# A change to a kernel

A Trainium2 kernel in raw Bass. Each change is traced through the code before it is run; then its result is given, and at the end why.

## The inputs

From the reference program:

~~~python
kernel_name = 'mk_seq_preln_d1_jaxref_r4_a9ee1f'
~~~

The reference program's inputs, by name, type and shape:

~~~text
L0_attn_x: float32 [2, 4096, 256]
L0_attn_Wq: float32 [256, 256]
L0_attn_Wk: float32 [256, 256]
L0_attn_Wv: float32 [256, 256]
L0_attn_Wo: float32 [256, 256]
L0_attn_lambda_q1: float32 [16]
L0_attn_lambda_k1: float32 [16]
L0_attn_lambda_q2: float32 [16]
L0_attn_lambda_k2: float32 [16]
L0_attn_ln_w: float32 [32]
L0_attn_ln_b: float32 [32]
L0_ffn_w_gate: float32 [256, 8]
L0_ffn_c_fc: float32 [8, 256, 768]
L0_ffn_c_proj: float32 [8, 384, 256]
~~~

## The kernel

This version passes the check below. Parts that the changes do not touch are left out, as marked.

~~~python
import math
import concourse.bass as bass
from concourse import mybir
from contextlib import ExitStack
P = 128
E = 256
H = 8
D = 16
DV = 2 * D
CAP = 1024
NEXP = 8
FF = 384
EPS_LN = 1e-5
EPS_RMS = 1e-8
LAMBDA_INIT = 0.8 - 0.6 * math.exp(-0.3 * 12)
SCORE_SCALE = 1.0 / D ** 0.25
COL_EXP, COL_W, COL_TOK, ROW = E, E + 2, E + 4, E + 8
OUT_OF_TABLE = float(1 << 20)
LN_EXP_SET = 6
# ... lines 20 to 28 stand in the diff
F32R = mybir.dt.float32r
BF16 = mybir.dt.bfloat16
I32 = mybir.dt.int32
U32 = mybir.dt.uint32
ALU = mybir.AluOpType
ACT = mybir.ActivationFunctionType
AX_X = mybir.AxisListType.X
def build_block(nc, x, wq, wk, wv, wo, lq1, lk1, lq2, lk2, ln_w, ln_b, w_gate, c_fc, c_proj, out):
    NTOK = x.shape[0] * x.shape[1]
    NT = NTOK // P
    NG = NT // GROUP
# ... lines 40 to 45 left out
    with ExitStack() as ctx:
# ... lines 47 to 50 left out
        def sem(name):
            return ctx.enter_context(nc.semaphore(name))
        two = range(2)
        ident = sb("ident", [P, P])
        tri = sb("tri", [P, P], BF16)
        ones = sb("ones", [P, P], BF16)
        eiota = sb("eiota", [P, NEXP])
        x_ring = sb("x_ring", [P, RING, XW])
        NHT = FF // P
        w1 = [sb(f"w1{b}", [P, 2, 2 * FF]) for b in two]
        w2 = [sb(f"w2{b}", [P, NHT, E]) for b in two]
        w1_hi, w1_lo = ([sb(f"w1_{part}{b}", [P, 2, 2 * FF], F32R) for b in two] for part in ("hi", "lo"))
        w2_hi, w2_lo = ([sb(f"w2_{part}{b}", [P, NHT, E], F32R) for b in two] for part in ("hi", "lo"))
        e_hit = [sb(f"e_hit{b}", [P, CB, 2]) for b in two]
        e_w2 = [sb(f"e_w2{b}", [P, CB, 2]) for b in two]
        e_w = [sb(f"e_w{b}", [P, CB]) for b in two]
        e_tok = [sb(f"e_tok{b}", [P, CB], I32) for b in two]
        with ExitStack() as first:
            def one(name, shape, dt=F32):
                return sb(name, shape, dt, first)
            def pair(name, shape, dt=F32):
                return [one(f"{name}{b}", shape, dt) for b in two]
            w_raw = one("w_raw", [P, 2, 3 * E + NEXP])
            wqkv = one("wqkv", [P, 2, 3 * E + AUX])
# ... lines 75 to 86 left out
            lam_in = one("lam_in", [P, 2, 2, D])
            lam_prod = one("lam_prod", [P, 2, D])
            lam_sum = one("lam_sum", [P, 2])
            lam_exp = one("lam_exp", [P, 2])
            neg_lam = one("neg_lam", [P, 1])
# ... lines 92 to 96 left out
            stat = one("stat", [P, RING, 2])
            stat_ln = one("stat_ln", [P, RING, 2])
            rstd = one("rstd", [P, RING, 2])
            rstd_sq = one("rstd_sq", [P, RING])
            neg_mr = one("neg_mr", [P, RING])
# ... lines 102 to 116 stand in the diff
            aT_ln = pair("aT_ln", [P, 2 * P])
            aT_rms = pair("aT_rms", [P, 2 * P])
# ... lines 119 to 135 stand in the diff
        silu = [sb(f"silu{b}", [P, CB * P]) for b in two]
        hidden = [sb(f"hidden{b}", [P, CB * P]) for b in two]
        y_sb = [sb(f"y_sb{b}", [P, CB, E]) for b in two]
        bank_t = pb("bank_t", [P, 4, P])
        bank_s = pb("bank_s", [P, 4, P])
        bank_qk = [pb(f"bank_qk{b}", [P, 2, E]) for b in two]
# ... lines 142 to 147 stand in the diff
                [bank_v[:, :], bank_a[0][:, :]]]
        p2_y = [bank_wo, bank_a[1]]
        x_loaded = [sem(f"x_loaded{c}") for c in range(4)]
        wqkv_loaded, w_loaded, wo_loaded = sem("wqkv_loaded"), sem("w_loaded"), sem("wo_loaded")
        consts, pool_chain = sem("consts"), sem("pool_chain")
        lam_chain, lam_ready, bias_chain = sem("lam_chain"), sem("lam_ready"), sem("bias_chain")
        filled = sem("filled")
        means_done, weights_centred, qk_means_used = sem("means_done"), sem("weights_centred"), sem("qk_means_used")
        wo_transposed, woT_copied, gate_folded, gate_copied, bias_done, bias_ready = (
            sem(n) for n in "wo_transposed woT_copied gate_folded gate_copied bias_done bias_ready".split())
        x_transposed, xT_copied, qk_done, v_done, k_copied, aux_copied, v_copied = (
# ... lines 159 to 168 stand in the diff
            sem(n) for n in "glog_ready gmax_ready gsub_ready gexp_done gsum_ready gtop_ready grec_ready gidx_ready".split())
        gweights_ready, gexperts_ready, gtokens_ready, ghot_ready, gmask_ready, gcount_ready, before_ready, pos_ready = (
            sem(n) for n in "gweights_ready gexperts_ready gtokens_ready ghot_ready gmask_ready gcount_ready before_ready pos_ready".split())
        over_ready, slot8_ready, sel_ready, slotf_ready, slot_ready = (
            sem(n) for n in "over_ready slot8_ready sel_ready slotf_ready slot_ready".split())
        scattered = [sem(f"scattered{r}") for r in range(ROWS)]
        x1_stored = sem("x1_stored")
        e_loaded = [sem(f"e_loaded{b}") for b in two]
        xe_loaded = [sem(f"xe_loaded{b}") for b in two]
        w_hi_ready, w_lo_ready = sem("w_hi_ready"), sem("w_lo_ready")
        hit_ready, wsel_ready, wts_ready, toks_ready = sem("hit_ready"), sem("wsel_ready"), sem("wts_ready"), sem("toks_ready")
        xe_transposed, x_hi_ready, x_lo_ready = (
            sem(n) for n in "xe_transposed x_hi_ready x_lo_ready".split())
        h_done, silu_done, gated, h_hi_ready, h_lo_ready = (
            sem(n) for n in "h_done silu_done gated h_hi_ready h_lo_ready".split())
        y_done = sem("y_done")
        y_scaled = sem("y_scaled")
        y_added = [sem(f"y_added{b}") for b in two]
        def past(eng, s, t, back=0, per=1):
            if isinstance(t, int):
                if t - back < 0:
                    return
            eng.wait_ge(s, (t - (back - 1)) * per)
        LAG_MAX = 16
        def row_free(eng, t, r):
            if isinstance(t, int) and t < ROWS:
# ... lines 195 to 199 left out
        def live(i, lag):
            return not isinstance(i, int) or 0 <= i - lag < NT
        def group_step(i, u, q, lag):
            if (u - lag) % GROUP or not live(i, lag):
                return None, None
            return q - lag // GROUP, ((u - lag) // GROUP) % 2
        def upto(eng, s, t, back=0):
            past(eng, s, min(t, NT - 1) if isinstance(t, int) else t, back)
# ... lines 208 to 217 left out
        def chunk_live(m, lag):
            return not isinstance(m, int) or 0 <= m - lag < CHUNKS
        def second_layer_after(m):
            return NHT - 1 if isinstance(m, int) and m == CHUNKS else 0
# ... lines 222 to 226 left out
        def _(sp):
# ... lines 228 to 233 left out
            for j, w in enumerate((wq, wk, wv)):
                sp.dma_start(w_raw[:, :, j * E:(j + 1) * E], w.rearrange("(k p) n -> p k n", p=P)).then_inc(wqkv_loaded, 16)
            sp.dma_start(w_raw[:, :, 3 * E:], w_gate.rearrange("(k p) n -> p k n", p=P)).then_inc(wqkv_loaded, 16)
            load_x(1)
            sp.dma_start(wo_aug[:, :, 0:E], wo.rearrange("(k p) n -> p k n", p=P)).then_inc(wo_loaded, 16)
            for i, v in enumerate((lq1, lk1, lq2, lk2)):
                sp.dma_start(lam_in[:, i // 2, i % 2, :], v.rearrange("(a d) -> a d", a=1).to_broadcast([P, D])).then_inc(w_loaded, 16)
# ... lines 241 to 245 left out
            sp.wait_ge(consts, 2)
# ... lines 247 to 252 left out
            for g in range(NG):
# ... lines 254 to 256 left out
                if g + RING // GROUP < NG:
# ... lines 258 to 263 left out
            def load_chunk(n, b):
# ... lines 265 to 269 left out
                s = src[n] if isinstance(n, int) else src[bass.ds(n, 1)].rearrange("n p b w -> (n p) b w")
# ... lines 271 to 286 left out
        def _(pool):
# ... lines 288 to 293 left out
            chain(pool.memset(ident[:, :], 0.0))
            pool.wait_ge(pool_chain, n)
            chain(pool.affine_select(out=ident[:, :], in_=ident[:, :], compare_op=ALU.not_equal, fill=1.0, base=0,
# ... lines 297 to 300 left out
            chain(pool.memset(wqkv[:, :, 3 * E + NEXP:], -1.0 / E))
            pool.wait_ge(pool_chain, n)
            pool.nop().then_inc(consts, 1)
# ... lines 304 to 313 left out
            for i, (t, step, base) in enumerate(((eiota, 1, 0), (elimit, CAP, CAP))):
# ... lines 315 to 320 left out
            chain(pool.memset(g_before[0][:, :], 0.0))
# ... lines 322 to 327 left out
            pool.nop().then_inc(consts, 1)
            def products(t, b):
                past(pool, w_ready, t)
                past(pool, v_copied, t)
                past(pool, a_summed, t, 2)
                pool.tensor_tensor(
                    v_prod[b][:, :, :].rearrange("p m (n e) -> p m n e", n=H),
                    w_att[b][:, :, :].rearrange("p n m -> p m n").unsqueeze(3).to_broadcast([P, H, H, DV]),
                    v_sb[b][:, :].rearrange("p (m e) -> p m e", m=H).unsqueeze(2).to_broadcast([P, H, H, DV]),
                    ALU.mult).then_inc(multiplied, 1)
            def row_waits(g):
                past(pool, slot_ready, g)
                past(pool, gweights_ready, g)
# ... lines 341 to 343 left out
                if isinstance(g, int) and g == 0:
                    pool.wait_ge(filled, 16 * (NEXP + 1))
            def scatter(r):
                gb, j = r // GROUP, r % GROUP
                for k in range(2):
                    pool.indirect_dma_start(
                        out=table, out_offset=bass.IndirectOffsetOnAxis(ap=g_slot[gb][:, j, k:k + 1], axis=0),
# ... lines 351 to 353 left out
            def step(i, u, q):
                if live(i, 0):
# ... lines 356 to 359 left out
                if live(i, SCATTER):
                    scatter((u - SCATTER) % ROWS)
            run_tiles(pool, step)
            def weights_low(e):
                for k, (w, hi, lo) in enumerate(((w1, w1_hi, w1_lo), (w2, w2_hi, w2_lo))):
# ... lines 365 to 368 left out
                    pool.tensor_tensor(lo[b][:, :, :].rearrange("p k n -> p (k n)"), w[b][:, :, :].rearrange("p k n -> p (k n)"),
                                       hi[b][:, :, :].rearrange("p k n -> p (k n)"), ALU.subtract).then_inc(w_lo_ready, 1)
            def add_chunk(n):
                past(pool, toks_ready, n)
                if n == 0:
                    pool.wait_ge(x1_stored, 16 * NG)
                if n % NCH == 0:
                    for b in two:
                        if n > 0:
                            pool.wait_ge(y_added[b], 16 * CB * (NCH // 2) * (n // NCH))
                for k in range(CB):
                    pool.wait_ge(y_scaled, n * CB + k + 1)
                    pool.indirect_dma_start(
                        out=out, out_offset=bass.IndirectOffsetOnAxis(ap=e_tok[n % 2][:, k:k + 1], axis=0),
                        in_=y_sb[n % 2][:, k, :], in_offset=None, compute_op=ALU.add,
# ... lines 384 to 389 left out
            for b in two:
                pool.wait_ge(y_added[b], 16 * CB * (NCH // 2) * NEXP)
        @block.scalar
        def _(act):
            act.add_instruction(mybir.InstLoadActFuncSet(name=nc.get_next_instruction_name(), ins=[], outs=[], act_func_set_id=LN_EXP_SET))
            act.wait_ge(consts, 1)
# ... lines 396 to 398 left out
            def copy_woT():
                act.wait_ge(wo_transposed, 1)
                nc.scalar.copy(woT[:, :, :].rearrange("p a b -> p (a b)"), bank_a[0][:, :]).then_inc(woT_copied, 1)
            def copy_gate():
                act.wait_ge(gate_folded, 1)
                nc.scalar.copy(wo_aug[:, :, E:], bank_a[1][:, 0:2 * AUX].rearrange("p (k c) -> p k c", k=2)).then_inc(gate_copied, 1)
            def copy_xT(t, b):
                past(act, x_transposed, t)
                past(act, v_done, t, 2)
                nc.scalar.copy(xT[b][:, :, :], bank_t[:, 0:2, :]).then_inc(xT_copied, 1)
            def copy_k(t, b):
                past(act, qk_done, t)
                past(act, qk_multiplied, t, 2)
                nc.scalar.activation(k_sb[b][:, :], bank_qk[b][:, 1, :], ACT.Copy, scale=SCORE_SCALE).then_inc(k_copied, 1)
            def copy_aux(t, u, g):
                past(act, v_done, t)
                past(act, glog_ready, g, RING // GROUP)
                nc.scalar.copy(x_ring[:, u, E:E + AUX], bank_v[:, E:E + AUX]).then_inc(aux_copied, 1)
# ... lines 417 to 424 left out
            def roots(i, s):
                if live(i, 2):
                    past(act, sq1_ready, i - 2)
                if live(i, 9):
                    past(act, sq2_ready, i - 9)
                nc.scalar.activation(stat_ln[:, s, :], stat[:, s, :], ACT.Ln, bias=eps_ln[:, :], scale=1.0 / E).then_inc(stat_log, 1)
                past(act, stat_log, i - 2)
                nc.scalar.activation(rstd_sq[:, s:s + 1], stat_ln[:, s, 0:1], ACT.Exp, scale=-1.0)
                nc.scalar.activation(rstd[:, s, :], stat_ln[:, s, :], ACT.Exp, scale=-0.5).then_inc(rstd_ready, 1)
            def copy_v(t, b, s):
# ... lines 435 to 444 stand in the diff
                nc.scalar.activation(probs[b][:, :, :], s_sub[b][:, :, :], ACT.Exp, scale=rstd_sq[:, s:s + 1]).then_inc(exp_done, 1)
            def square_a(t, b):
                past(act, a_summed, t)
                past(act, ms_done, t, 2)
                nc.scalar.activation(aT_sq[b][:, :], bank_a[b][:, 0:E], ACT.Square).then_inc(a_squared, 1)
# ... lines 450 to 463 left out
            def exp_gate(g, gb):
                past(act, gsub_ready, g)
                past(act, gidx_ready, g, 2)
                past(act, gsum_ready, g, 2)
                nc.scalar.activation(g_exp[gb][:, :, :], g_sub[gb][:, :, :], ACT.Exp).then_inc(gexp_done, 1)
            def step(i, u, q):
# ... lines 470 to 477 stand in the diff
                    copy_xT(i, u % 2)
                if live(i, 10):
                    normalise2(i - 10, (u - 10) % RING, (u - 10) % ROWS, (u - 2) % RING)
                if live(i, 2):
                    copy_aux(i - 2, (u - 2) % RING, q if u % GROUP >= 2 else q - 1)
                    squares1(i - 2, (u - 2) % RING, col)
                if live(i, 3):
                    exp_scores(i - 3, (u - 3) % 2, (u - 2) % RING)
                if live(i, 2) or live(i, 9):
                    roots(i, col)
                if live(i, 1):
                    copy_k(i - 1, (u - 1) % 2)
                if isinstance(i, int) and i == 1:
                    lambda_exps()
                if isinstance(i, int) and i == 3:
                    copy_woT()
                if isinstance(i, int) and i == 4:
                    copy_gate()
                if live(i, 2):
                    copy_v(i - 2, u % 2, col)
                if live(i, 6):
# ... lines 499 to 502 left out
                if live(i, 5):
                    square_a(i - 5, (u - 5) % 2)
            run_tiles(act, step)
            def weights_high(e, b):
# ... lines 507 to 509 left out
                nc.scalar.copy(w1_hi[b][:, :, :], w1[b][:, :, :]).then_inc(w_hi_ready, 1)
                past(act, y_done, e, 2, NCH * 2)
                nc.scalar.copy(w2_hi[b][:, :, :], w2[b][:, :, :]).then_inc(w_hi_ready, 1)
            def input_high(n, b):
                past(act, h_done, n, 2, NHT)
                past(act, x_lo_ready, n, 2, 2)
                for k in range(2):
                    act.wait_ge(xe_transposed, n * 2 + k + 1)
                    nc.scalar.copy(x_hi[b][:, k, :], p2_xT[k]).then_inc(x_hi_ready, 1)
# ... lines 519 to 522 left out
            def hidden_high(n, b, j, q):
# ... lines 524 to 527 left out
                nc.scalar.copy(h_hi[b][:, j, :], hidden[q][:, :]).then_inc(h_hi_ready, 1)
            def scale_output(n, b):
                act.wait_ge(wts_ready, n + 1)
                if not isinstance(n, int) or n >= 2:
# ... lines 532 to 552 left out
        def _(pe):
            pe.wait_ge(consts, 1)
            def weight_means():
                pe.wait_ge(wqkv_loaded, 16 * 4)
                for k in range(2):
                    last = nc.tensor.matmul(bank_qk[0][:, :, :].rearrange("p a e -> p (a e)"), mean_w[:, :], w_raw[:, k, 0:2 * E],
                                            start=(k == 0), stop=(k == 1))
                last.then_inc(means_done, 1)
                for k in range(2):
                    last = nc.tensor.matmul(bank_v[:, 0:E + NEXP], mean_w[:, :], w_raw[:, k, 2 * E:], start=(k == 0), stop=(k == 1))
                last.then_inc(means_done, 1)
            def transpose_wo():
                pe.wait_ge(wo_loaded, 16)
                for j in range(2):
                    for k in range(2):
                        last = nc.tensor.transpose(bank_a[0][:, j * E + k * P:j * E + (k + 1) * P], wo_aug[:, k, j * P:(j + 1) * P], ident[:, :])
                last.then_inc(wo_transposed, 1)
            def fold_gate():
                pe.wait_ge(woT_copied, 1)
                for k in range(2):
                    for j in range(2):
                        last = nc.tensor.matmul(bank_a[1][:, k * AUX:(k + 1) * AUX], woT[:, j, k * P:(k + 1) * P], wqkv[:, j, 3 * E:],
                                                start=(j == 0), stop=(j == 1))
                last.then_inc(gate_folded, 1)
            def bias_row():
                pe.wait_ge(gate_copied, 1)
                pe.wait_ge(lam_ready, 3)
                for k in range(2):
                    last = nc.tensor.matmul(bank_wo[:, 0:E + AUX], lnwb_s[:, 1:2].to_broadcast([P, P]), wo_aug[:, k, :],
                                            start=(k == 0), stop=(k == 1))
                last.then_inc(bias_done, 1)
            def transpose_x(t, u, g):
# ... lines 585 to 587 left out
                if g is not None:
                    past(pe, slot8_ready, g)
                for k in range(2):
                    last = nc.tensor.transpose(bank_t[:, k, :], x_ring[:, u, k * P:(k + 1) * P], ident[:, :])
# ... lines 592 to 598 stand in the diff
                    last = nc.tensor.matmul(bank_qk[b][:, :, :].rearrange("p a e -> p (a e)"), xT[b][:, k, :],
                                            wqkv[:, k, 0:2 * E], start=(k == 0), stop=(k == 1))
                last.then_inc(qk_done, 1)
            def project_v(t, b):
                past(pe, aux_copied, t, 1)
                past(pe, v_copied, t, 1)
                for k in range(2):
# ... lines 606 to 624 stand in the diff
                if isinstance(t, int) and t < 2:
                    pe.wait_ge((woT_copied, gate_copied)[t], 1)
                for m in range(H):
                    for k in range(2):
                        last = nc.tensor.matmul(bank_a[b][:, k * P:(k + 1) * P], v_prod[b][:, m, k * P:(k + 1) * P], ident[:, :],
                                                is_transpose=True, start=(m == 0 and k == 0), stop=(m == H - 1), skip_group_check=True)
# ... lines 631 to 634 left out
            def out_project(t, b):
                past(pe, an_ready, t)
                past(pe, x1_ready, t, 1)
                if isinstance(t, int) and t == 0:
# ... lines 639 to 642 left out
            def positions(g, gb, i):
                past(pe, gmask_ready, g)
                past(pe, before_ready, g, 1)
                upto(pe, xT_copied, i)
                nc.tensor.matmul(slots_ps, tri[:, :], g_mask[gb][:, :, :], start=True, stop=False)
                nc.tensor.matmul(slots_ps, ones[:, :], g_before[gb][:, :].unsqueeze(1).to_broadcast([P, GROUP, NEXP]),
                                 start=False, stop=False)
                for j in range(GROUP - 1):
                    after = GROUP - 1 - j
                    nc.tensor.matmul(slots_ps[:, j + 1:, :], ones[:, :],
                                     g_mask[gb][:, j, :].unsqueeze(1).to_broadcast([P, after, NEXP]), start=False, stop=False)
                nc.tensor.matmul(slots_ps, ones[0:1, :], ebase[:, :].unsqueeze(1).to_broadcast([1, GROUP, NEXP]),
                                 start=False, stop=True).then_inc(pos_ready, 1)
            POS = 14
# ... lines 657 to 674 stand in the diff
                    transpose_wo()
                if isinstance(i, int) and i == 3:
                    fold_gate()
                if isinstance(i, int) and i == 4:
                    bias_row()
                if live(i, 8):
                    out_project(i - 8, u % 2)
                g, gb = group_step(i, u, q, POS)
                if g is not None:
                    positions(g, gb, i)
# ... lines 685 to 691 stand in the diff
                    past(pe, x_lo_ready, n * 2 + k, 2)
                    for q in range(CB):
                        last = nc.tensor.transpose(p2_xT[k][:, q * P:(q + 1) * P], xe[b][:, q, k * P:(k + 1) * P], ident[:, :])
                    last.then_inc(xe_transposed, 1)
# ... lines 696 to 729 left out
                        second_layer(m - 2, b2, wb2)
            run_chunks(pe, chunk_step)
        @block.vector
        def _(dve):
# ... lines 734 to 749 stand in the diff
                                        ALU.subtract).then_inc(weights_centred, 1)
            def lambda_terms():
                dve.wait_ge(w_loaded, W_LOADS)
                nc.vector.tensor_tensor(lam_prod[:, :, :], lam_in[:, :, 0, :], lam_in[:, :, 1, :], ALU.mult).then_inc(lam_chain, 1)
                nc.vector.tensor_scalar(lnwb_s[:, 0:1], lnwb[:, 0:1], 1.0 - LAMBDA_INIT, None, ALU.mult).then_inc(lam_ready, 1)
                nc.vector.tensor_scalar(lnwb_s[:, 1:2], lnwb[:, 1:2], 1.0 - LAMBDA_INIT, None, ALU.mult).then_inc(lam_ready, 1)
                dve.wait_ge(lam_chain, 1)
                nc.vector.tensor_reduce(lam_sum[:, :], lam_prod[:, :, :], AX_X, ALU.add).then_inc(lam_chain, 1)
            def lambda_difference():
                dve.wait_ge(lam_ready, 3)
                nc.vector.tensor_tensor(neg_lam[:, :], lam_exp[:, 1:2], lam_exp[:, 0:1], ALU.subtract).then_inc(lam_chain, 1)
                dve.wait_ge(lam_chain, 3)
                nc.vector.tensor_scalar(neg_lam[:, :], neg_lam[:, :], LAMBDA_INIT, None, ALU.subtract).then_inc(lam_chain, 1)
                dve.wait_ge(lam_chain, 4)
            def bias_split():
# ... lines 765 to 770 left out
                dve.wait_ge(consts, 2)
# ... lines 772 to 774 left out
                after(nc.vector.tensor_tensor(bias_r[0][:, :], bias_f[:, :], bias_h[0][:, :], ALU.subtract))
                after(nc.vector.tensor_copy(bias_h[1][:, :], bias_r[0][:, :]))
                after(nc.vector.tensor_tensor(bias_r[1][:, :], bias_r[0][:, :], bias_h[1][:, :], ALU.subtract))
                after(nc.vector.tensor_copy(bias_h[2][:, :], bias_r[1][:, :]))
                after(nc.vector.tensor_scalar(bias_s[0][:, :], bias_h[0][:, :], ident[:, 0:1], None, ALU.mult))
                after(nc.vector.scalar_tensor_tensor(out=bias_s[1][:, :], in0=bias_h[1][:, :], scalar=ident[:, 1:2], in1=bias_s[0][:, :],
# ... lines 781 to 829 stand in the diff
                nc.vector.scalar_tensor_tensor(out=aT_n[b][:, :], in0=bank_a[b][:, 0:E], scalar=lnwb_s[:, 0:1], in1=aT_rms[b][:, :],
                                               op0=ALU.mult, op1=ALU.mult).then_inc(an_ready, 1)
            def attention_added(t, u):
                past(dve, wo_done, t)
                nc.vector.tensor_tensor(x_ring[:, u, 0:E + AUX], bank_wo[:, 0:E + AUX], x_ring[:, u, 0:E + AUX], ALU.add).then_inc(x1_ready, 1)
            def gate_logits(g, gb, u0):
                s0 = (u0 + 8) % RING
                past(dve, x1_ready, g, 0, GROUP)
                past(dve, rstd_ready, g * GROUP + GROUP - 1 + 7)
                nc.vector.tensor_tensor(g_log[gb][:, :, :], x_ring[:, u0:u0 + GROUP, E:E + NEXP],
                                        rstd[:, s0:s0 + GROUP, 1].unsqueeze(2).to_broadcast([P, GROUP, NEXP]),
# ... lines 841 to 850 stand in the diff
                nc.vector.tensor_reduce(g_sum[gb][:, :], g_exp[gb][:, :, :], AX_X, ALU.add).then_inc(gsum_ready, 1)
                for j in range(GROUP):
                    last = nc.vector.max(g_top[gb][:, j, :], g_exp[gb][:, j, :])
                last.then_inc(gtop_ready, 1)
# ... lines 855 to 861 stand in the diff
                last.then_inc(gidx_ready, 1)
            def row_weights(g, gb):
# ... lines 864 to 870 stand in the diff
                                      g_idx[gb][:, :, 0:2]).then_inc(gexperts_ready, 1)
            def row_tokens(g, gb):
                src = tok_all[:, g * GROUP:(g + 1) * GROUP] if isinstance(g, int) else tok_all[:, bass.ds(g * GROUP, GROUP)]
# ... lines 874 to 893 stand in the diff
                                        ALU.is_ge).then_inc(over_ready, 1)
            def slot_pushed(g, gb):
                past(dve, over_ready, g)
                nc.vector.scalar_tensor_tensor(out=g_slot8[gb][:, :, :], in0=g_over[gb][:, :, :], scalar=OUT_OF_TABLE,
# ... lines 898 to 911 stand in the diff
                gt, bt = group_step(i, u, q, TOPS)
                gh, bh = group_step(i, u, q, HOTS)
                gs, bs = group_step(i, u, q, SLOTS_AT)
                gc, bc = group_step(i, u, q, SELECTS)
                if isinstance(i, int) and i == 0:
                    centre_weights()
                    lambda_terms()
                if isinstance(i, int) and i == 2:
                    lambda_difference()
                if gc is not None:
                    slot_select(gc, bc)
                if gh is not None:
                    gate_indices(gh, bh)
                    row_weights(gh, bh)
                    row_tokens(gh, bh)
# ... lines 927 to 931 left out
                if live(i, 7):
# ... lines 933 to 943 left out
                if live(i, 2):
                    prob_difference(i - 2, u % 2)
                if live(i, 0):
                    score_products(i, u % 2)
                if live(i, 1):
                    score_max(i - 1, (u - 1) % 2)
                if live(i, 5):
                    scale_a(i - 5, (u - 5) % 2)
# ... lines 952 to 960 stand in the diff
                    gate_top(gt, bt)
                if ga is not None:
                    gate_logits(ga, ba, (u - LOGITS) % RING)
                if live(i, 1):
                    prob_reciprocal(i - 1, (u - 1) % 2)
                if gt is not None:
                    gate_reciprocal(gt, bt)
# ... lines 968 to 974 stand in the diff
            def slot_terms(n, b, e):
                dve.wait_ge(xe_loaded[b], (n - b) * 8 + 16)
                number = eiota[:, e:e + 1] if isinstance(e, int) else eiota[:, bass.ds(e, 1)]
                nc.vector.tensor_scalar(e_hit[b][:, :, :], xe[b][:, :, COL_EXP:COL_EXP + 2], number, None, ALU.is_equal).then_inc(hit_ready, 1)
                past(dve, hit_ready, n)
                nc.vector.tensor_tensor(e_w2[b][:, :, :], e_hit[b][:, :, :], xe[b][:, :, COL_W:COL_W + 2], ALU.mult).then_inc(wsel_ready, 1)
                past(dve, wsel_ready, n)
                past(dve, y_scaled, n, 2, CB)
                nc.vector.tensor_reduce(e_w[b][:, :], e_w2[b][:, :, :], AX_X, ALU.add).then_inc(wts_ready, 1)
                if not isinstance(n, int) or n >= 2:
                    dve.wait_ge(y_added[b], (n - b) * (8 * CB))
                nc.vector.tensor_copy(e_tok[b][:, :], xe[b][:, :, COL_TOK]).then_inc(toks_ready, 1)
            def input_low(n, b):
                for k in range(2):
                    past(dve, x_hi_ready, n * 2 + k)
                    nc.vector.tensor_tensor(x_lo[b][:, k, :], p2_xT[k], x_hi[b][:, k, :], ALU.subtract).then_inc(x_lo_ready, 1)
            def gate_hidden(n, j, q):
                past(dve, silu_done, n * NHT + j)
                past(dve, h_hi_ready, n * NHT + j, 2)
                nc.vector.tensor_tensor(hidden[q][:, :], silu[q][:, :], p2_h[q][1], ALU.mult).then_inc(gated, 1)
            def hidden_low(n, b, j, q):
                past(dve, h_hi_ready, n * NHT + j)
                nc.vector.tensor_tensor(h_lo[b][:, j, :], hidden[q][:, :], h_hi[b][:, j, :], ALU.subtract).then_inc(h_lo_ready, 1)
# ... lines 998 to 1029 left out
~~~

## The check

Each version is built for the chip and then run in the instruction-level simulator with its race detector on. The run must end, and the outputs must be finite and agree with the reference within bounds. A version can fail by a data race, a semaphore race, a deadlock, NaN or inf, wrong values, a read of memory that it has not written, or a refusal by the build. The simulator fills memory that was never written with NaN and refuses most reads of bytes that still belong to an earlier tile.

## Change 1, to the kernel above

~~~diff
--- before.py
+++ after.py
@@ -20,9 +20,6 @@
 GROUP = 4
 RING = 16
 ROWS = 8
-D_DVE = 12
-D_PE = D - D_DVE
-Q_DVE = H * 2 * D_DVE
 AUX = NEXP + 1
 XW = E + AUX + 1
 F32 = mybir.dt.float32
@@ -102,15 +99,12 @@
             sq_junk = one("sq_junk", [P, 2, E])
             xT = pair("xT", [P, 2, P])
             k_sb, v_sb = pair("k_sb", [P, E]), pair("v_sb", [P, E])
-            qk_dve = pair("qk_dve", [P, H * H * 2 * D_DVE])
-            qk_pe = pair("qk_pe", [P, D_PE, 2 * H * H])
-            s_part = pair("s_part", [P, 2 * H * H])
-            sT_sb = pair("sT_sb", [P, P])
+            qk_prod = pair("qk_prod", [P, H * H * 2 * D])
             s_max = pair("s_max", [P, 2 * H])
             s_sub = pair("s_sub", [P, 2 * H, H])
             probs = pair("probs", [P, 2 * H, H])
-            p_sum, p_rec = pair("p_sum", [P, 2 * H]), pair("p_rec", [P, 2 * H])
-            p_norm = pair("p_norm", [P, 2, H * H])
+            p_sum = pair("p_sum", [P, 2 * H])
+            p_second = pair("p_second", [P, H * H])
             w_att = pair("w_att", [P, H, H])
             v_prod = pair("v_prod", [P, H, H * DV])
             aT_sq = pair("aT_sq", [P, 2 * P])
@@ -119,17 +113,14 @@
             aT_n = pair("aT_n", [P, 2 * P])
             rows = one("rows", [P, ROWS, ROW])
             g_log = pair("g_log", [P, GROUP, NEXP])
-            g_max = pair("g_max", [P, GROUP])
             g_sub, g_exp = pair("g_sub", [P, GROUP, NEXP]), pair("g_exp", [P, GROUP, NEXP])
-            g_sum, g_rec = pair("g_sum", [P, GROUP]), pair("g_rec", [P, GROUP])
+            g_sum = pair("g_sum", [P, GROUP])
             g_top, g_idx = pair("g_top", [P, GROUP, 8]), pair("g_idx", [P, GROUP, 8], U32)
-            g_hot = pair("g_hot", [P, GROUP, 2, NEXP])
             g_mask = pair("g_mask", [P, GROUP, NEXP], BF16)
-            g_count = pair("g_count", [P, NEXP])
             g_before = pair("g_before", [P, NEXP], BF16)
             g_over, g_slot8 = pair("g_over", [P, GROUP, NEXP]), pair("g_slot8", [P, GROUP, NEXP])
             g_sel = pair("g_sel", [P, GROUP, 2, NEXP])
-            g_slotf, g_slot = pair("g_slotf", [P, GROUP, 2]), pair("g_slot", [P, GROUP, 2], I32)
+            g_slot = pair("g_slot", [P, GROUP, 2], I32)
         xe = [sb(f"xe{b}", [P, CB, ROW]) for b in two]
         x_hi, x_lo = ([sb(f"x_{part}{b}", [P, 2, CB * P], F32R) for b in two] for part in ("hi", "lo"))
         h_hi, h_lo = ([sb(f"h_{part}{b}", [P, NHT, CB * P], F32R) for b in two] for part in ("hi", "lo"))
@@ -142,6 +133,16 @@
         bank_v = pb("bank_v", [P, 2 * E])
         bank_a = [pb(f"bank_a{b}", [P, 2 * E]) for b in two]
         bank_wo = pb("bank_wo", [P, 2 * E])
+        in_s = bank_s[:, :, :].rearrange("p b q -> p (b q)")
+        scores = [in_s[:, b * P:(b + 1) * P] for b in two]
+        p_first = in_s[:, 2 * P:2 * P + H * H]
+        p_rec = in_s[:, 3 * P:3 * P + 2 * H]
+        g_hot = in_s[:, 400:464].rearrange("p (j k e) -> p j k e", k=2, e=NEXP)
+        eiota_ps = in_s[:, 464:464 + NEXP]
+        g_max = in_s[:, 472:472 + GROUP]
+        g_rec = in_s[:, 476:476 + GROUP]
+        g_count = in_s[:, 480:480 + NEXP]
+        g_slotf = in_s[:, 488:488 + 2 * GROUP].rearrange("p (j k) -> p j k", k=2)
         slots_ps = bank_t[:, 2, 0:GROUP * NEXP].rearrange("p (j e) -> p j e", e=NEXP)
         p2_xT = [bank_t[:, :, :].rearrange("p b q -> p (b q)"), bank_s[:, :, :].rearrange("p b q -> p (b q)")]
         p2_h = [[bank_qk[0][:, :, :].rearrange("p b q -> p (b q)"), bank_qk[1][:, :, :].rearrange("p b q -> p (b q)")],
@@ -159,10 +160,10 @@
             sem(n) for n in "x_transposed xT_copied qk_done v_done k_copied aux_copied v_copied".split())
         sq1_ready, sq2_ready, stat_log, rstd_ready, neg_mr_ready, xn2_ready = (
             sem(n) for n in "sq1_ready sq2_ready stat_log rstd_ready neg_mr_ready xn2_ready".split())
-        qk_pe_multiplied, qk_multiplied, part_ready, sT_done, sT_copied, scores_back = (
-            sem(n) for n in "qk_pe_multiplied qk_multiplied part_ready sT_done sT_copied scores_back".split())
-        smax_ready, ssub_ready, exp_done, psum_ready, prec_ready, pnorm_ready, w_ready, multiplied = (
-            sem(n) for n in "smax_ready ssub_ready exp_done psum_ready prec_ready pnorm_ready w_ready multiplied".split())
+        qk_multiplied, scores_ready, const_ready = (
+            sem(n) for n in "qk_multiplied scores_ready const_ready".split())
+        smax_ready, ssub_ready, exp_done, psum_ready, prec_ready, psecond_ready, pnorm_ready, w_ready, multiplied = (
+            sem(n) for n in "smax_ready ssub_ready exp_done psum_ready prec_ready psecond_ready pnorm_ready w_ready multiplied".split())
         a_summed, a_squared, ms_done, ms_log, rms_ready, an_ready, wo_done, x1_ready = (
             sem(n) for n in "a_summed a_squared ms_done ms_log rms_ready an_ready wo_done x1_ready".split())
         glog_ready, gmax_ready, gsub_ready, gexp_done, gsum_ready, gtop_ready, grec_ready, gidx_ready = (
@@ -435,10 +436,6 @@
                 past(act, rstd_ready, t)
                 past(act, multiplied, t, 2)
                 nc.scalar.activation(v_sb[b][:, :], bank_v[:, 0:E], ACT.Copy, scale=rstd[:, s, 0:1]).then_inc(v_copied, 1)
-            def copy_sT(t, b):
-                past(act, sT_done, t)
-                past(act, scores_back, t, 2)
-                nc.scalar.copy(sT_sb[b][:, :], bank_s[:, 0, :]).then_inc(sT_copied, 1)
             def exp_scores(t, b, s):
                 past(act, ssub_ready, t)
                 past(act, pnorm_ready, t, 2)
@@ -470,8 +467,6 @@
                 col = (u - 1) % RING
                 if live(i, 9):
                     squares2(i - 9, (u - 9) % RING, col)
-                if live(i, 3):
-                    copy_sT(i - 3, (u - 3) % 2)
                 if live(i, 7):
                     rms_a(i - 7, (u - 7) % 2)
                 if live(i, 0):
@@ -592,7 +587,7 @@
                 last.then_inc(x_transposed, 1)
             def project_qk(t, b):
                 if isinstance(t, int) and t == 0:
-                    pe.wait_ge(weights_centred, 9)
+                    pe.wait_ge(weights_centred, 2)
                 past(pe, xT_copied, t)
                 past(pe, qk_multiplied, t, 2)
                 for k in range(2):
@@ -606,19 +601,6 @@
                     last = nc.tensor.matmul(bank_v[:, 0:E + AUX], xT[b][:, k, :], wqkv[:, k, 2 * E:],
                                             start=(k == 0), stop=(k == 1))
                 last.then_inc(v_done, 1)
-            def sum_scores(t, b):
-                past(pe, qk_pe_multiplied, t)
-                past(pe, ssub_ready, t, 1)
-                for d in range(D_PE):
-                    nc.tensor.matmul(bank_s[:, 0, :], qk_pe[b][:, d, :], ident[:, :], is_transpose=True,
-                                     start=(d == 0), stop=False, skip_group_check=True)
-            def sum_scores_part(t, b):
-                past(pe, part_ready, t)
-                nc.tensor.matmul(bank_s[:, 0, :], s_part[b][:, :], ident[:, :], is_transpose=True,
-                                 start=False, stop=True, skip_group_check=True).then_inc(sT_done, 1)
-            def scores_to_tokens(t, b):
-                past(pe, sT_copied, t)
-                nc.tensor.transpose(bank_s[:, 1, :], sT_sb[b][:, :], ident[:, :]).then_inc(scores_back, 1)
             def sum_heads(t, b):
                 past(pe, multiplied, t)
                 past(pe, an_ready, t, 2)
@@ -657,18 +639,12 @@
             def step(i, u, q):
                 if live(i, 6):
                     sum_heads(i - 6, u % 2)
-                if live(i, 3):
-                    sum_scores(i - 3, (u - 3) % 2)
                 if live(i, 0):
                     transpose_x(i, u, group_step(i, u, q, POS + 1)[0])
                 if isinstance(i, int) and i == 0:
                     weight_means()
-                if live(i, 3):
-                    sum_scores_part(i - 3, (u - 3) % 2)
                 if live(i, 2):
                     project_v(i - 2, u % 2)
-                if live(i, 3):
-                    scores_to_tokens(i - 3, (u - 3) % 2)
                 if live(i, 1):
                     project_qk(i - 1, (u - 1) % 2)
                 if isinstance(i, int) and i == 2:
@@ -685,7 +661,7 @@
                 if live(i, 6):
                     mean_squares(i - 6, u % 2)
             run_tiles(pe, step)
-            pe.wait_ge(slot8_ready, NG)
+            pe.wait_ge(slot_ready, NG)
             def take_in(n, b):
                 pe.wait_ge(xe_loaded[b], (n - b) * 8 + 16)
                 for k in range(2):
@@ -734,16 +710,9 @@
             dve.wait_ge(consts, 1)
             def centre_weights():
                 dve.wait_ge(means_done, 1)
-                for j in range(2):
-                    for k in range(2):
-                        given = w_raw[:, k, j * E:(j + 1) * E].rearrange("p (s d) -> p s d", d=D)
-                        mean = bank_qk[0][:, j, :].rearrange("p (s d) -> p s d", d=D)
-                        nc.vector.tensor_tensor(wqkv[:, k, j * E:j * E + Q_DVE].rearrange("p (s d) -> p s d", d=D_DVE),
-                                                given[:, :, 0:D_DVE], mean[:, :, 0:D_DVE], ALU.subtract).then_inc(weights_centred, 1)
-                        nc.vector.tensor_tensor(wqkv[:, k, j * E + Q_DVE:(j + 1) * E].rearrange("p (d c n) -> p n c d", c=2, n=H),
-                                                given[:, :, D_DVE:].rearrange("p (n c) d -> p n c d", c=2),
-                                                mean[:, :, D_DVE:].rearrange("p (n c) d -> p n c d", c=2),
-                                                ALU.subtract).then_inc(weights_centred, 1)
+                nc.vector.tensor_tensor(wqkv[:, :, 0:2 * E], w_raw[:, :, 0:2 * E],
+                                        bank_qk[0][:, :, :].rearrange("p a e -> p (a e)").unsqueeze(1).to_broadcast([P, 2, 2 * E]),
+                                        ALU.subtract).then_inc(weights_centred, 1)
                 dve.wait_ge(means_done, 2)
                 nc.vector.tensor_tensor(wqkv[:, :, 2 * E:3 * E + NEXP], w_raw[:, :, 2 * E:],
                                         bank_v[:, 0:E + NEXP].unsqueeze(1).to_broadcast([P, 2, E + NEXP]),
@@ -781,49 +750,55 @@
                                                      op0=ALU.mult, op1=ALU.add))
                 nc.vector.scalar_tensor_tensor(out=bias_parts[:, :], in0=bias_h[2][:, :], scalar=ident[:, 2:3], in1=bias_s[1][:, :],
                                                op0=ALU.mult, op1=ALU.add).then_inc(bias_ready, 1)
+            def numbers_of_experts():
+                dve.wait_ge(consts, 2)
+                nc.vector.tensor_copy(eiota_ps, eiota[:, :]).then_inc(const_ready, 1)
             def score_products(t, b):
                 past(dve, k_copied, t)
-                past(dve, sT_done, t, 2)
-                q4 = bank_qk[b][:, 0, Q_DVE:].rearrange("p (f n) -> p f n", n=H).unsqueeze(3).to_broadcast([P, 2 * D_PE, H, H])
-                k4 = k_sb[b][:, Q_DVE:].rearrange("p (f m) -> p f m", m=H).unsqueeze(2).to_broadcast([P, 2 * D_PE, H, H])
-                nc.vector.tensor_tensor(qk_pe[b][:, :, :].rearrange("p d (c n m) -> p (d c) n m", c=2, n=H), q4, k4,
-                                        ALU.mult).then_inc(qk_pe_multiplied, 1)
-                past(dve, part_ready, t, 2)
-                q4 = bank_qk[b][:, 0, 0:Q_DVE].rearrange("p (n f) -> p n f", n=H).unsqueeze(2).to_broadcast([P, H, H, 2 * D_DVE])
-                k4 = k_sb[b][:, 0:Q_DVE].rearrange("p (m f) -> p m f", m=H).unsqueeze(1).to_broadcast([P, H, H, 2 * D_DVE])
-                nc.vector.tensor_tensor(qk_dve[b][:, :].rearrange("p (n m f) -> p n m f", n=H, m=H), q4, k4,
+                past(dve, scores_ready, t, 2)
+                q4 = bank_qk[b][:, 0, :].rearrange("p (n f) -> p n f", n=H).unsqueeze(2).to_broadcast([P, H, H, 2 * D])
+                k4 = k_sb[b][:, :].rearrange("p (m f) -> p m f", m=H).unsqueeze(1).to_broadcast([P, H, H, 2 * D])
+                nc.vector.tensor_tensor(qk_prod[b][:, :].rearrange("p (n m f) -> p n m f", n=H, m=H), q4, k4,
                                         ALU.mult).then_inc(qk_multiplied, 1)
-            def score_part(t, b):
+            def score_sum(t, b):
                 past(dve, qk_multiplied, t)
-                past(dve, sT_done, t, 2)
-                nc.vector.tensor_reduce(s_part[b][:, :].rearrange("p (c s) -> p s c", c=2),
-                                        qk_dve[b][:, :].rearrange("p (s c d) -> p s c d", c=2, d=D_DVE), AX_X,
-                                        ALU.add).then_inc(part_ready, 1)
+                past(dve, ssub_ready, t, 2)
+                nc.vector.tensor_reduce(scores[b].rearrange("p (c s) -> p s c", c=2),
+                                        qk_prod[b][:, :].rearrange("p (s c d) -> p s c d", c=2, d=D), AX_X,
+                                        ALU.add).then_inc(scores_ready, 1)
             def score_max(t, b):
-                past(dve, scores_back, t)
-                nc.vector.tensor_reduce(s_max[b][:, :], bank_s[:, 1, :].rearrange("p (s m) -> p s m", m=H),
+                past(dve, scores_ready, t)
+                nc.vector.tensor_reduce(s_max[b][:, :], scores[b].rearrange("p (s m) -> p s m", m=H),
                                         AX_X, ALU.max).then_inc(smax_ready, 1)
             def score_subtract(t, b):
                 past(dve, smax_ready, t)
                 past(dve, exp_done, t, 2)
-                nc.vector.tensor_tensor(s_sub[b][:, :, :], bank_s[:, 1, :].rearrange("p (s m) -> p s m", m=H),
+                nc.vector.tensor_tensor(s_sub[b][:, :, :], scores[b].rearrange("p (s m) -> p s m", m=H),
                                         s_max[b][:, :].unsqueeze(2).to_broadcast([P, 2 * H, H]), ALU.subtract).then_inc(ssub_ready, 1)
             def prob_sum(t, b):
                 past(dve, exp_done, t)
                 nc.vector.tensor_reduce(p_sum[b][:, :], probs[b][:, :, :], AX_X, ALU.add).then_inc(psum_ready, 1)
             def prob_reciprocal(t, b):
                 past(dve, psum_ready, t)
-                nc.vector.reciprocal(p_rec[b][:, :], p_sum[b][:, :]).then_inc(prec_ready, 1)
-            def prob_normalise(t, b):
+                past(dve, pnorm_ready, t, 1)
+                nc.vector.reciprocal(p_rec, p_sum[b][:, :]).then_inc(prec_ready, 1)
+            def prob_second(t, b):
                 past(dve, prec_ready, t)
-                nc.vector.tensor_tensor(p_norm[b][:, :, :].rearrange("p c (n m) -> p (c n) m", m=H), probs[b][:, :, :],
-                                        p_rec[b][:, :].unsqueeze(2).to_broadcast([P, 2 * H, H]), ALU.mult).then_inc(pnorm_ready, 1)
+                past(dve, w_ready, t, 1)
+                nc.vector.scalar_tensor_tensor(out=p_second[b][:, :].rearrange("p (n m) -> p n m", m=H), in0=probs[b][:, H:, :],
+                                               scalar=neg_lam[:, :], in1=p_rec[:, H:].unsqueeze(2).to_broadcast([P, H, H]),
+                                               op0=ALU.mult, op1=ALU.mult).then_inc(psecond_ready, 1)
+            def prob_first(t, b):
+                past(dve, prec_ready, t)
+                past(dve, w_ready, t, 1)
+                nc.vector.tensor_tensor(p_first.rearrange("p (n m) -> p n m", m=H), probs[b][:, 0:H, :],
+                                        p_rec[:, 0:H].unsqueeze(2).to_broadcast([P, H, H]), ALU.mult).then_inc(pnorm_ready, 1)
             def prob_difference(t, b):
                 past(dve, pnorm_ready, t)
+                past(dve, psecond_ready, t)
                 past(dve, multiplied, t, 2)
-                nc.vector.scalar_tensor_tensor(out=w_att[b][:, :, :].rearrange("p n m -> p (n m)"),
-                                               in0=p_norm[b][:, 1, :], scalar=neg_lam[:, :], in1=p_norm[b][:, 0, :],
-                                               op0=ALU.mult, op1=ALU.add).then_inc(w_ready, 1)
+                nc.vector.tensor_tensor(w_att[b][:, :, :].rearrange("p n m -> p (n m)"), p_first, p_second[b][:, :],
+                                        ALU.add).then_inc(w_ready, 1)
             def scale_a(t, b):
                 past(dve, rms_ready, t)
                 past(dve, wo_done, t, 2)
@@ -841,10 +816,10 @@
                                         ALU.mult).then_inc(glog_ready, 1)
             def gate_max(g, gb):
                 past(dve, glog_ready, g)
-                nc.vector.tensor_reduce(g_max[gb][:, :], g_log[gb][:, :, :], AX_X, ALU.max).then_inc(gmax_ready, 1)
+                nc.vector.tensor_reduce(g_max, g_log[gb][:, :, :], AX_X, ALU.max).then_inc(gmax_ready, 1)
             def gate_subtract(g, gb):
                 past(dve, gmax_ready, g)
-                nc.vector.tensor_tensor(g_sub[gb][:, :, :], g_log[gb][:, :, :], g_max[gb][:, :].unsqueeze(2).to_broadcast([P, GROUP, NEXP]),
+                nc.vector.tensor_tensor(g_sub[gb][:, :, :], g_log[gb][:, :, :], g_max.unsqueeze(2).to_broadcast([P, GROUP, NEXP]),
                                         ALU.subtract).then_inc(gsub_ready, 1)
             def gate_top(g, gb):
                 past(dve, gexp_done, g)
@@ -855,7 +830,7 @@
             def gate_reciprocal(g, gb):
                 past(dve, gsum_ready, g)
                 past(dve, gtop_ready, g)
-                nc.vector.reciprocal(g_rec[gb][:, :], g_sum[gb][:, :]).then_inc(grec_ready, 1)
+                nc.vector.reciprocal(g_rec, g_sum[gb][:, :]).then_inc(grec_ready, 1)
             def gate_indices(g, gb):
                 for j in range(GROUP):
                     last = nc.vector.max_index(g_idx[gb][:, j, :], g_top[gb][:, j, :], g_exp[gb][:, j, :])
@@ -864,7 +839,7 @@
                 past(dve, grec_ready, g)
                 past(dve, xn2_ready, g, 0, GROUP)
                 nc.vector.tensor_tensor(rows[:, gb * GROUP:(gb + 1) * GROUP, COL_W:COL_W + 2], g_top[gb][:, :, 0:2],
-                                        g_rec[gb][:, :].unsqueeze(2).to_broadcast([P, GROUP, 2]), ALU.mult).then_inc(gweights_ready, 1)
+                                        g_rec.unsqueeze(2).to_broadcast([P, GROUP, 2]), ALU.mult).then_inc(gweights_ready, 1)
             def row_experts(g, gb):
                 past(dve, gidx_ready, g)
                 nc.vector.tensor_copy(rows[:, gb * GROUP:(gb + 1) * GROUP, COL_EXP:COL_EXP + 2],
@@ -874,20 +849,22 @@
                 nc.vector.tensor_copy(rows[:, gb * GROUP:(gb + 1) * GROUP, COL_TOK], src).then_inc(gtokens_ready, 1)
             def expert_hot(g, gb):
                 past(dve, gexperts_ready, g)
+                past(dve, sel_ready, g, 1)
+                dve.wait_ge(const_ready, 1)
                 nc.vector.tensor_tensor(
-                    g_hot[gb][:, :, :, :],
+                    g_hot,
                     rows[:, gb * GROUP:(gb + 1) * GROUP, COL_EXP:COL_EXP + 2].unsqueeze(3).to_broadcast([P, GROUP, 2, NEXP]),
-                    eiota[:, :].unsqueeze(1).unsqueeze(1).to_broadcast([P, GROUP, 2, NEXP]), ALU.is_equal).then_inc(ghot_ready, 1)
+                    eiota_ps.unsqueeze(1).unsqueeze(1).to_broadcast([P, GROUP, 2, NEXP]), ALU.is_equal).then_inc(ghot_ready, 1)
             def expert_mask(g, gb):
                 past(dve, ghot_ready, g)
-                nc.vector.tensor_tensor(g_mask[gb][:, :, :], g_hot[gb][:, :, 0, :], g_hot[gb][:, :, 1, :], ALU.add).then_inc(gmask_ready, 1)
+                nc.vector.tensor_reduce(g_mask[gb][:, :, :], g_hot.rearrange("p j k e -> p j e k"), AX_X, ALU.max).then_inc(gmask_ready, 1)
             def expert_count(g, gb):
                 past(dve, gmask_ready, g)
-                nc.vector.tensor_reduce(g_count[gb][:, :], g_mask[gb][:, :, :].rearrange("p j e -> p e j"), AX_X, ALU.add).then_inc(gcount_ready, 1)
+                nc.vector.tensor_reduce(g_count, g_mask[gb][:, :, :].rearrange("p j e -> p e j"), AX_X, ALU.add).then_inc(gcount_ready, 1)
             def expert_before(g, gb):
                 past(dve, gcount_ready, g)
                 past(dve, pos_ready, g, 1)
-                nc.vector.tensor_tensor(g_before[1 - gb][:, :], g_before[gb][:, :], g_count[gb][:, :], ALU.add).then_inc(before_ready, 1)
+                nc.vector.tensor_tensor(g_before[1 - gb][:, :], g_before[gb][:, :], g_count, ALU.add).then_inc(before_ready, 1)
             def slot_over(g, gb):
                 past(dve, pos_ready, g)
                 nc.vector.tensor_tensor(g_over[gb][:, :, :], slots_ps, elimit[:, :].unsqueeze(1).to_broadcast([P, GROUP, NEXP]),
@@ -898,14 +875,14 @@
                                                in1=slots_ps, op0=ALU.mult, op1=ALU.add).then_inc(slot8_ready, 1)
             def slot_select(g, gb):
                 past(dve, slot8_ready, g)
-                nc.vector.tensor_tensor(g_sel[gb][:, :, :, :], g_hot[gb][:, :, :, :],
+                nc.vector.tensor_tensor(g_sel[gb][:, :, :, :], g_hot,
                                         g_slot8[gb][:, :, :].unsqueeze(2).to_broadcast([P, GROUP, 2, NEXP]), ALU.mult).then_inc(sel_ready, 1)
             def slot_sum(g, gb):
                 past(dve, sel_ready, g)
-                nc.vector.tensor_reduce(g_slotf[gb][:, :, :], g_sel[gb][:, :, :, :], AX_X, ALU.add).then_inc(slotf_ready, 1)
+                nc.vector.tensor_reduce(g_slotf, g_sel[gb][:, :, :, :], AX_X, ALU.add).then_inc(slotf_ready, 1)
             def slot_integer(g, gb):
                 past(dve, slotf_ready, g)
-                nc.vector.tensor_copy(g_slot[gb][:, :, :], g_slotf[gb][:, :, :]).then_inc(slot_ready, 1)
+                nc.vector.tensor_copy(g_slot[gb][:, :, :], g_slotf).then_inc(slot_ready, 1)
             LOGITS, TOPS, HOTS, SLOTS_AT, SELECTS = 10, 11, 12, 13, 14
             def step(i, u, q):
                 ga, ba = group_step(i, u, q, LOGITS)
@@ -952,9 +929,10 @@
                 if live(i, 1):
                     score_subtract(i - 1, (u - 1) % 2)
                 if live(i, 0):
-                    score_part(i, u % 2)
+                    score_sum(i, u % 2)
                 if isinstance(i, int) and i == 4:
                     bias_split()
+                    numbers_of_experts()
                 if live(i, 1):
                     prob_sum(i - 1, (u - 1) % 2)
                 if gt is not None:
@@ -968,7 +946,8 @@
                 if ga is not None:
                     gate_max(ga, ba)
                 if live(i, 1):
-                    prob_normalise(i - 1, (u - 1) % 2)
+                    prob_second(i - 1, (u - 1) % 2)
+                    prob_first(i - 1, (u - 1) % 2)
                 if ga is not None:
                     gate_subtract(ga, ba)
             run_tiles(dve, step)
~~~

### Trace

1. Hunks in order.
 - The constants `D_DVE`, `D_PE`, `Q_DVE` go.
 - SBUF: `qk_dve`, `qk_pe`, `s_part`, `sT_sb`, `p_rec`, `p_norm`, `g_max`, `g_rec`, `g_hot`, `g_count`, `g_slotf` go. `qk_prod` [P, 2048] and `p_second` [P, 64] come.
 - PSUM: `bank_s` is cut into `scores`, `p_first`, `p_rec`, `g_hot`, `eiota_ps`, `g_max`, `g_rec`, `g_count`, `g_slotf`.
 - Semaphores: `scores_ready`, `const_ready`, `psecond_ready` replace the part, sT and back ones.
 - ACT loses `copy_sT`. PE loses three score functions, waits for `weights_centred` at 2, and enters phase 2 on `slot_ready`.
 - DVE: one centring instruction for q and k, `numbers_of_experts`, `score_sum`, `prob_second`, `prob_first`, a new `prob_difference`, and gate operands in PSUM.

2. Do the slices of `bank_s` overlap? In fp32 columns: scores 0-127 and 128-255, `p_first` 256-319, `p_rec` 384-399, `g_hot` 400-463, `eiota_ps` 464-471, `g_max` 472-475, `g_rec` 476-479, `g_count` 480-487, `g_slotf` 488-495. All are disjoint and end below 512. SBUF shrinks: 2048 floats replace 1536 + 512, and several buffers are gone.

3. Are the operands legal? The Trainium skill's PSUM page allows a VectorE instruction one tensor input from PSUM and asks for 4-byte writes.
 - `score_subtract`: `scores` in PSUM, `s_max` in SBUF.
 - `prob_second` and `prob_first`: `p_rec` in PSUM, `probs` in SBUF.
 - `prob_difference`: `p_first` in PSUM, `p_second[b]` in SBUF.
 - `expert_hot`: `rows` in SBUF, `eiota_ps` in PSUM. `slot_select`: `g_hot` in PSUM, `g_slot8` in SBUF. `expert_before`: `g_count` in PSUM, `g_before` in SBUF. The gate subtract and weights have the same form.
 - The bf16 output of `expert_mask` goes to SBUF from a max, which adds nothing up.
 The slices are fp32 if `pb` defaults to it, as its use for matmul outputs indicates. Every instruction has one PSUM tensor at most.

4. Does the count 2 on `weights_centred` agree? `centre_weights` now increments once for q and k and once for v and the gate, so 2. `project_qk(0)` overwrites `bank_qk[0]` only after both, and the single q/k instruction has read the means by then.

5. Is the new layout consistent? q columns are natural (n c d), and `f` is (c d) of 32. `score_sum` splits `qk_prod` as (s c d) with s = (n m), reduces d, and writes (c s). `score_max` groups by (c n) over m. Rows 0:H of `probs` are c = 0 and H: are c = 1. w = first + neg_lam·second, the same formula as before.

6. Are single-buffered reuses ordered? DVE runs in program order, but the skill's VectorE page warns that a same-engine read-after-write is not made safe by that alone, so each reuse is checked for a wait.
 - `scores[b]`: `past(dve, ssub_ready, t, 2)` follows both readers of tile t-2.
 - `p_rec`: `past(dve, pnorm_ready, t, 1)`; `prob_first` is the later of its readers.
 - `p_first`: `past(dve, w_ready, t, 1)`; step i issues `prob_difference(i - 2)` before `prob_first(i - 1)`, so the wait cannot block itself.
 - `probs[b]`: ACT waits for `pnorm_ready` of t-2, issued after `prob_second`.
 - `g_hot`: `past(dve, sel_ready, g, 1)`; group g's select lag is 14, so `slot_select(g-1)` runs at i = 4g+10 against `expert_hot(g)` at 4g+12.
 - `g_max`: `gate_top(g-1)` waits for `gexp_done`, which ACT raises after `gsub_ready`.
 These close.

7. Is `eiota_ps` written before its first read? `numbers_of_experts` runs at i = 4, and `expert_hot(0)` at i = 12 behind `dve.wait_ge(const_ready, 1)`. Yes.

8. Can PE meet DVE in `bank_s`? In phase 1 PE and ACT no longer touch it. Phase 2's `p2_xT[1]` is written after `pe.wait_ge(slot_ready, NG)`, and `slot_integer` of the last group is DVE's last phase 1 use of the bank: it falls at about i = NT+10, `prob_first(NT-1)` at i = NT. No bank conflict is seen.

9. Who writes `neg_lam` before its first reader? Outside `lambda_difference` it used to be read only in `prob_difference(i - 2, ...)`, hence first at i = 2. Now `prob_second` has `scalar=neg_lam[:, :]` and is called under `if live(i, 1):` as `prob_second(i - 1, (u - 1) % 2)`. The reader has moved one step earlier. By hand:
 - DVE i = 0: `centre_weights()`, `lambda_terms()`, `score_products(0)`, `score_sum(0)`. `lambda_terms` writes `lam_prod`, `lnwb_s` and `lam_sum`, not `neg_lam`.
 - DVE i = 1: `live(1, 1)` is true because 0 <= 0 < NT. `score_max(0)`, `score_subtract(0)`, `prob_sum(0)` and `prob_reciprocal(0)` run, then `prob_second(0)`. Its waits are `prec_ready` at 1 and, for t = 0, none on `w_ready`, since `past` returns when `t - back < 0`. It reads `neg_lam`.
 - DVE i = 2: `if isinstance(i, int) and i == 2: lambda_difference()` writes `neg_lam` for the first time, after `dve.wait_ge(lam_ready, 3)`.

10. Could another line fill `neg_lam` earlier? The printed writers are the two instructions of `lambda_difference`, both at i = 2. The `one("neg_lam", [P, 1])` allocation writes nothing. No memset of it is printed. The left-out DVE step lines sit after the `lambda_difference` call, whose printed place and condition are unchanged. DVE is in order, so no schedule puts the i = 2 write before the i = 1 read.

11. Consequence: tile 0's `p_second[0]` is computed from bytes never written, which the simulator holds as NaN. It would then pass through `prob_difference(0)` into `w_att`, `v_prod` and the output. Secondly, `lambda_difference`'s write has no printed wait on `psecond_ready`, so that same-engine write after the read is possibly unordered too; it comes later.

12. Deadlock check: new DVE waits (`scores_ready`, `ssub_ready`, `psecond_ready`, `pnorm_ready`, `w_ready`, `sel_ready`, `const_ready`) are raised by DVE instructions issued earlier, and `bias_split` has already passed `dve.wait_ge(consts, 2)` before `numbers_of_experts` repeats it. The removed ACT and PE work took its waits with it. No cycle is seen.

13. Weighing: the read of `neg_lam` at i = 1 is certain on every schedule and is met on the first tile, ahead of the possible unordered write at i = 2. The forecast is a failure by a read of memory never written. Its symptom would be NaN, so E is the neighbouring label.

Verdict before the run: it reads memory that it has not written, or goes out of bounds (chance of passing: 4 in 100).

### Result

The version read memory that it had not written, or went out of bounds.

~~~text
RuntimeError: Attempt to read data for sbuf tensor neg_lam (id: 53) accessed memory that's uninitialized
~~~

## Trying a fix

Step 9 of the trace already found this fault: the message's tensor `neg_lam` (id 53) is read by `prob_second(0)` at i = 1, while `lambda_difference()` first writes it at i = 2. The repair has to finish both writes before that read. Moving the call to i = 1 does so, as it precedes the reader there.

~~~diff
--- before.py
+++ after.py
@@ -894,5 +894,5 @@
                     centre_weights()
                     lambda_terms()
-                if isinstance(i, int) and i == 2:
+                if isinstance(i, int) and i == 1:
                     lambda_difference()
                 if gc is not None:
~~~

At i = 1 `lambda_difference()` writes `neg_lam` and waits for `lam_chain` at 4 before `prob_second(0)`. Its wait for `lam_ready` at 3 likely rests on `lambda_exps()`, which ACT issues right after `copy_k(0)`; DVE already needed that copy at i = 0, so no cycle arises. No count or space changes, and the possible late write is gone too. What remains is a fault hidden in the reused slices of `bank_s` or in left-out lines. Chance of passing: 89 in 100.

The patched version passed the check.

The run confirms that `neg_lam` is now written before its first read and that the wait on `lam_ready` ends. The patched version was not run on a chip. The patch cures the fault and keeps the whole change. It gives up one step of slack between `lambda_exps` and the DVE wait for it. The forecast's producer of the third `lam_ready` increment was a guess at left-out lines, marked "likely".

## Why change 1 failed

The rule, that memory must be written before it is read, comes from the stated check. Before the change these lines were protected by their step: outside `lambda_difference`, `neg_lam` was read only in `prob_difference(i - 2, u % 2)`, first at i = 2, where `lambda_difference()` comes earlier in the same step and ends with `dve.wait_ge(lam_chain, 4)`.

On a chip (not run) tile 0's second softmax part would be scaled by leftover SBUF bytes, so its results could be wrong.

The trace in hindsight. Steps 9 and 10 decided it, and their numbers recount correctly. The last sentence of step 3, one PSUM tensor at most, holds for inputs only: `prob_first` reads `p_rec` and writes `p_first`, and `expert_hot` reads `eiota_ps` and writes `g_hot`, all in PSUM. The rule cited there limits inputs, so legality is not affected.

Steps 6, 7 and 8 place `expert_hot`, `slot_select` and `slot_integer` in the tile loop. The `slot_select` call is printed, but those of `expert_hot` and `slot_integer` are left out, so i = 4g+12 and NT+10 for them are assumed.

Step 11's second doubt, the write after the read at i = 2, is absent from the patched version: there `lambda_difference` precedes every `prob_second`. The pass also bears out, in the simulator, the bank slicing and waits of steps 2 to 8. NaN spreading to the output was not seen, since the read itself was refused.

To carry over. When a fused operation is split and one part moves to an earlier pipeline step, check for each operand it takes along, one-time constants included, that the write is complete before the new first read. The writer may stand in an earlier step or, as in the patch, earlier in the same step with a wait between them.
